# A change to a kernel

A Trainium2 kernel in Tile. Each change is traced through the code before it is run; then its result is given, and at the end why.

## The inputs

From the reference program:

~~~python
kernel_name = 'mk_xattn_seq_d1_seqx_r4_088bf2'
_drawn_inputs = setup_inputs
def setup_inputs(seed: int=0):
    np.random.seed(seed)
    _w = jnp.asarray
    def _rec_inputs():
        import jax
        import jax.numpy as jnp
        _rk = jax.random.key(seed)
        x = -0.000719 + 1.001 * jax.random.normal(jax.random.fold_in(_rk, 1), (8, 112, 320), jnp.float32)
        _lenS = 112 - jax.random.randint(jax.random.fold_in(_rk, 7), (8,), 0, max(1, 112 // 4) + 1, jnp.int32)
        _lenS2 = 375 - jax.random.randint(jax.random.fold_in(_rk, 8), (8,), 0, max(1, 375 // 4) + 1, jnp.int32)
        _ctx_2048P = jax.random.normal(jax.random.fold_in(_rk, 11), (8, 16, 512), jnp.float32)
        _ctx_2048c = jax.random.dirichlet(jax.random.fold_in(_rk, 511), 0.3 * jnp.ones((16,), jnp.float32), (8, 375))
        _ctx_2048t = jnp.einsum('bsk,bkd->bsd', _ctx_2048c, _ctx_2048P)
        _ctx_2048t = _ctx_2048t * jax.lax.rsqrt(jnp.mean(jnp.square(_ctx_2048t)) + 1e-12) * 0.953939
        ctx_2048 = 0.00257118 + 0.99863 * (_ctx_2048t + 0.3 * jax.random.normal(jax.random.fold_in(_rk, 611), (8, 375, 512), jnp.float32))
        fside_S_0 = jax.random.uniform(jax.random.fold_in(_rk, 12), (112,), jnp.float32, 0.0, 0.999706)
        return (x, ctx_2048, fside_S_0)
    x, ctx_2048, fside_S_0 = _rec_inputs()
    def _L0_xattn_setup():
        import jax, jax.numpy as jnp
        import numpy as np
        HEADS = 20
        NUM_TOKENS = 4
        IP_SCALE = 1.0
        SEM_SCALE = 0.5
        RESCALE = 1.0
        EPS = 1e-12
        def _l2norm(x, axis=-1):
            n = jnp.sqrt(jnp.sum(x * x, axis=axis, keepdims=True))
            return x / jnp.maximum(n, EPS)
        key = jax.random.key(seed)
        ks = jax.random.split(key, 10)
        B, S, C = (2, 256, 320)
        T, E = (81, 512)
        inp = {'hidden_states': jax.random.normal(ks[0], (B, S, C), jnp.float32), 'encoder_hidden_states': jax.random.normal(ks[1], (B, T, E), jnp.float32), 'spatial_mask': jax.random.uniform(ks[2], (S,), jnp.float32), 'W_q': jax.random.normal(ks[3], (C, C), jnp.float32) * C ** (-0.5), 'W_k': jax.random.normal(ks[4], (E, C), jnp.float32) * E ** (-0.5), 'W_v': jax.random.normal(ks[5], (E, C), jnp.float32) * E ** (-0.5), 'W_k_ip': jax.random.normal(ks[6], (E, C), jnp.float32) * E ** (-0.5), 'W_v_ip': jax.random.normal(ks[7], (E, C), jnp.float32) * E ** (-0.5), 'W_out': jax.random.normal(ks[8], (C, C), jnp.float32) * C ** (-0.5), 'b_out': jnp.zeros((C,), jnp.float32)}
        return inp
    _L0_xattn_all = _L0_xattn_setup()
    _L0_xattn_in = {k: v for k, v in _L0_xattn_all.items() if k in ('W_q', 'W_k', 'W_v', 'W_k_ip', 'W_v_ip', 'W_out', 'b_out')}
    del _L0_xattn_all
    return {'x': x, 'ctx_2048': ctx_2048, 'fside_S_0': fside_S_0, 'L0_xattn_W_q': _L0_xattn_in['W_q'], 'L0_xattn_W_k': _L0_xattn_in['W_k'], 'L0_xattn_W_v': _L0_xattn_in['W_v'], 'L0_xattn_W_k_ip': _L0_xattn_in['W_k_ip'], 'L0_xattn_W_v_ip': _L0_xattn_in['W_v_ip'], 'L0_xattn_W_out': _L0_xattn_in['W_out'], 'L0_xattn_b_out': _L0_xattn_in['b_out']}
def setup_inputs(seed=0):
    import zlib
    import numpy as np
    out = dict(_drawn_inputs(seed))
    spreads = {'L0_xattn_b_out': (0.0, 0.1)}
    factors = {}
    for name, (base, spread) in spreads.items():
        noise = np.random.default_rng([zlib.crc32(name.encode()), seed]).standard_normal(out[name].shape)
        drawn = base * np.exp(spread * noise) if base else spread * noise
        out[name] = jnp.asarray(drawn.astype(out[name].dtype))
    for name, factor in factors.items():
        out[name] = (out[name] * factor).astype(out[name].dtype)
    return out
~~~

## The kernel

This version passes the check below.

~~~python
from contextlib import ExitStack
import concourse.bass as bass
import concourse.tile as tile
from concourse import mybir
from concourse.masks import make_identity
from concourse._compat import with_exitstack
F32 = mybir.dt.float32
AF = mybir.ActivationFunctionType
ALU = mybir.AluOpType
AX = mybir.AxisListType
HEADS = 20
NIP = 4
SEM_SCALE = 0.5
EPS = 1e-12
@with_exitstack
def kernel_body(
    ctx: ExitStack,
    tc: tile.TileContext,
    x: bass.AP,
    ehs: bass.AP,
    smask: bass.AP,
    w_q: bass.AP,
    w_k: bass.AP,
    w_v: bass.AP,
    w_k_ip: bass.AP,
    w_v_ip: bass.AP,
    w_out: bass.AP,
    b_out: bass.AP,
    out: bass.AP,
):
    nc = tc.nc
    P = 128
    B, S, C = x.shape
    T, E = ehs.shape[1:]
    H = HEADS
    D = C // H
    TT = T - NIP
    NT = (T + P - 1) // P
    TP = NT * P
    NE = E // P
    HC = P // D
    NC = (C + P - 1) // P
    CP = NC * P
    FULL = C // P
    REST = C - FULL * P
    RG = 32
    HN = H * NIP
    VW = NIP + 1 + D
    UW = TT + VW
    UV = UW - D
    SCALE = D ** -0.5
    N = B * NIP
    GROUP = 4
    NG = H // GROUP
    BLK = TP // RG
    QN = P // RG
    WC = [UW - c * P for c in range(NT)]
    GCOL = [sum(WC[:c]) for c in range(NT + 1)]
    GW = GCOL[NT]
    UCOL = QN * GW
    assert (H, D, NC, NT, P) == (20, 16, 3, 3, 128) and RG == 2 * D
    groups = [[i * HC + 2 * a + r for a in range(GROUP)] for i in range(2) for r in range(2)]
    groups.append([2 * HC + a for a in range(GROUP)])
    const = ctx.enter_context(tc.tile_pool(name="const", bufs=1))
    io = ctx.enter_context(tc.tile_pool(name="io", bufs=2))
    work = ctx.enter_context(tc.tile_pool(name="work", bufs=2))
    small = ctx.enter_context(tc.tile_pool(name="small", bufs=3))
    dram = ctx.enter_context(tc.tile_pool(name="dram", bufs=2, space=bass.MemoryType.DRAM))
    ps_qd = ctx.enter_context(tc.tile_pool(name="ps_qd", bufs=4, space=bass.MemoryType.PSUM))
    ps_sc = ctx.enter_context(tc.tile_pool(name="ps_sc", bufs=2, space=bass.MemoryType.PSUM))
    ps_mm = ctx.enter_context(tc.tile_pool(name="ps_mm", bufs=2, space=bass.MemoryType.PSUM))
    def bank(name, spare=False):
        if spare:
            return ps_sc.tile([P, 512], F32, tag="sc", name=name)
        return ps_mm.tile([P, 512], F32, tag="mm", name=name)
    engines = {mybir.EngineType.PE, mybir.EngineType.SP, mybir.EngineType.DVE}
    ctx.enter_context(tc.manual_schedule(engines=engines))
    prologue = ctx.enter_context(ExitStack())
    prologue.enter_context(tc.manual_schedule())
    x_sb = const.tile([S, B, C], F32, tag="x_sb", name="x_sb")
    wq_sb = const.tile([P, NC, CP], F32, tag="wq_sb", name="wq_sb")
    wk_sb = const.tile([P, NE, CP], F32, tag="wk_sb", name="wk_sb")
    wv_sb = const.tile([P, NE, C + REST], F32, tag="wv_sb", name="wv_sb")
    wip = work.tile([P, UCOL], F32, tag="u", name="wip")
    wkip_sb = wip[:, : NE * CP].rearrange("p (e f) -> p e f", f=CP)
    wvip_sb = wip[:, NE * CP : NE * (CP + C)].rearrange("p (e f) -> p e f", f=C)
    wo_sb = const.tile([P, NC, C], F32, tag="wo_sb", name="wo_sb")
    ip_sb = const.tile([N, E], F32, tag="ip_sb", name="ip_sb")
    sm_sb = const.tile([S, 1], F32, tag="sm_sb", name="sm_sb")
    bias_sb = const.tile([S, C], F32, tag="bias_sb", name="bias_sb")
    def load_channels(eng, t, w):
        eng.dma_start(t[:, :FULL, :C], w[: FULL * P, :].rearrange("(i p) f -> p i f", p=P))
        eng.dma_start(t[:REST, FULL, :C], w[FULL * P :, :])
    def load_embed(eng, t, w):
        eng.dma_start(t[:, :, :C], w.rearrange("(e p) f -> p e f", p=P))
    def spread(eng, t):
        v = t[:, :, FULL * P :].rearrange("p k (a r d) -> p k a r d", r=2, d=D)
        for a in (3, 2, 1):
            eng.tensor_copy(v[:, :, a, 0, :], v[:, :, a // 2, a % 2, :])
        eng.memset(v[:, :, :, 1, :], 0.0)
    def load_ctx(b):
        ct = io.tile([P, NT, E], F32, tag="ct", name=f"ct_{b}")
        for c in range(NT):
            rows = min(P, T - c * P)
            some = rows - rows % 16
            nc.sync.dma_start(ct[:some, c, :], ehs[b, c * P : c * P + some, :])
            if some < rows:
                nc.sync.dma_start(ct[some:rows, c, :], ehs[b, c * P + some : c * P + rows, :])
        return ct
    loaded = {0: load_ctx(0)}
    nc.scalar.dma_start(ip_sb, ehs[:, TT:, :])
    wv_in = work.tile([P, BLK, P], F32, tag="xgT", name="wv_in")
    wv_in = wv_in.rearrange("p j k -> p (j k)")[:, : NE * C].rearrange("p (e f) -> p e f", f=C)
    load_embed(nc.sync, wv_in, w_v)
    nc.sync.dma_start(x_sb[:, 0, :], x[0])
    load_channels(nc.sync, wq_sb, w_q)
    load_embed(nc.sync, wk_sb, w_k)
    loaded[1] = load_ctx(1)
    ident = const.tile([P, P], F32, tag="ident", name="ident")
    make_identity(nc, ident)
    nc.gpsimd.memset(wq_sb[REST:, FULL, :], 0.0)
    half = const.tile([P, P], F32, tag="half", name="half")
    nc.gpsimd.memset(half, 1.0)
    for q in range(QN):
        nc.gpsimd.memset(half[q * RG : (q + 1) * RG, q * RG : (q + 1) * RG], 0.5)
    hmask = const.tile([P, HC], F32, tag="hmask", name="hmask")
    nc.vector.tensor_reduce(
        hmask, ident.rearrange("p (h d) -> p h d", d=D), AX.X, ALU.add
    )
    nc.vector.tensor_scalar_mul(hmask, hmask, SCALE)
    emask = const.tile([P, 2], F32, tag="emask", name="emask")
    nc.vector.tensor_reduce(
        emask, hmask.rearrange("p (g r) -> p r g", r=2), AX.X, ALU.add
    )
    ug = const.tile([P, GCOL[NT]], F32, tag="ug", name="ug")
    for c in range(NT):
        nc.gpsimd.memset(ug[:, GCOL[c + 1] - D - 1 : GCOL[c + 1] - D], 1.0)
        nc.gpsimd.memset(ug[:, GCOL[c + 1] - D : GCOL[c + 1]], 0.0)
    NX = 2
    x_ring = []
    for i in range(NX):
        xt = const.tile([P, QN, TP], F32, tag=f"xg_{i}", name=f"xg_{i}")
        nc.gpsimd.memset(xt, 0.0)
        x_ring.append(xt)
    attn_ring = []
    for i in range(2):
        attn_ring.append(const.tile([S, CP], F32, tag=f"attn_{i}", name=f"attn_{i}"))
    k3 = const.tile([P, NT, GROUP, 2, D], F32, tag="k3", name="k3")
    def more_constants():
        nc.gpsimd.memset(k3[:, :, :, 1, :], 0.0)
        nc.gpsimd.memset(wo_sb[REST:, FULL, :], 0.0)
        for at in attn_ring:
            nc.gpsimd.memset(at[:, C:], 0.0)
    ipT = const.tile([P, NE, N], F32, tag="ipT", name="ipT")
    ipnT = const.tile([P, NE, N], F32, tag="ipnT", name="ipnT")
    kip = const.tile([P, NC, N], F32, tag="kip", name="kip")
    kipb = const.tile([P, NC, HC, NIP], F32, tag="kipb", name="kipb")
    vipd = dram.tile([N, C], F32, tag="vipd", name="vipd", bufs=1)
    vipx = dram.tile([2, H, NIP, C], F32, tag="vipx", name="vipx", bufs=1)
    def order_values():
        wv_by = wv_sb[:, :, :C].rearrange("p e (a g d) -> p e a g d", g=NG, d=D)
        for i in range(FULL):
            nc.vector.tensor_copy(
                wv_by[:, :, :, 2 * i : 2 * i + 2, :],
                wv_in[:, :, i * P : (i + 1) * P].rearrange("p e (a r d) -> p e a r d", r=2, d=D),
            )
        nc.vector.tensor_copy(
            wv_by[:, :, :, 2 * FULL, :],
            wv_in[:, :, FULL * P :].rearrange("p e (a d) -> p e a d", d=D),
        )
    def normalised_prompts():
        sq = work.tile([N, E], F32, tag="ipn", name="ipsq", bufs=1)
        ss = small.tile([N, 1], F32, tag="ipss", name="ipss", bufs=1)
        nc.vector.tensor_tensor_reduce(
            out=sq, in0=ip_sb, in1=ip_sb, scale=1.0, scalar=0.0, op0=ALU.mult, op1=ALU.add,
            accum_out=ss,
        )
        nc.vector.tensor_scalar_max(ss, ss, EPS * EPS)
        rn = small.tile([N, 1], F32, tag="iprn", name="iprn", bufs=1)
        nc.scalar.activation(rn, ss, AF.Sqrt)
        nc.vector.reciprocal(rn, rn)
        ipn = work.tile([N, E], F32, tag="ipn", name="ipn", bufs=1)
        nc.vector.tensor_scalar(ipn, ip_sb, rn, 0.5, op0=ALU.mult, op1=ALU.mult)
        yield
        for src, dst, n in ((ipn, ipnT, "n"), (ip_sb, ipT, "r")):
            ps = bank(f"ps_ipT{n}")
            for e in range(NE):
                nc.tensor.transpose(
                    ps[:, e * N : (e + 1) * N], src[:, e * P : (e + 1) * P], ident[:N, :N]
                )
            nc.vector.tensor_copy(
                dst, ps[:, : NE * N].rearrange("p (e n) -> p e n", n=N)
            )
        yield
    def prompt_projections():
        spread(nc.gpsimd, wkip_sb)
        for i in range(NC):
            ps = bank(f"ps_kip{i}")
            for e in range(NE):
                nc.tensor.matmul(
                    ps[:, :N],
                    wkip_sb[:, e, i * P : (i + 1) * P],
                    ipT[:, e, :],
                    start=(e == 0),
                    stop=(e == NE - 1),
                )
            nc.scalar.copy(kip[:, i, :], ps[:, :N])
            nc.vector.tensor_tensor(
                kipb[:, i],
                kip[:, i, :NIP].unsqueeze(1).to_broadcast([P, HC, NIP]),
                hmask.unsqueeze(2).to_broadcast([P, HC, NIP]),
                ALU.mult,
            )
            yield
        ps = bank("ps_vip")
        for e in range(NE):
            nc.tensor.matmul(
                ps[:N, :C], ipT[:, e, :], wvip_sb[:, e, :], start=(e == 0), stop=(e == NE - 1)
            )
        vip = work.tile([N, C], F32, tag="vip", name="vip", bufs=1)
        nc.scalar.copy(vip, ps[:N, :C])
        yield
        nc.sync.dma_start(vipd, vip)
        yield
    queries = {}
    pairs = [[0]] + [list(range(b, min(b + 2, B))) for b in range(1, B, 2)]
    def project_queries(bs):
        n = len(bs)
        xT = work.tile([P, NC, 2 * S], F32, tag="xT", name=f"xT_{bs[0]}", bufs=1)
        qm = work.tile([P, NC, 2, 2 * S], F32, tag="qm", name=f"qm_{bs[0]}", bufs=2)
        qT = const.tile([P, NC, S], F32, tag="qT", name="qT") if bs[0] == 0 else None
        for j, b in enumerate(bs):
            queries[b] = (qT, qm, j)
        nc.gpsimd.memset(xT[REST:, FULL, :], 0.0)
        for i in range(NC):
            cn = min(P, C - i * P)
            if bs[0] == 0:
                ps = ps_qd.tile([P, 512], F32, tag="qd", name=f"ps_x_0_{i}")
            else:
                ps = bank(f"ps_x_{bs[0]}_{i}", spare=bs[0] > 1 and i > 0)
            for j, b in enumerate(bs):
                nc.tensor.transpose(
                    ps[:cn, j * S : (j + 1) * S], x_sb[:, b, i * P : i * P + cn], ident[:S, :S]
                )
            nc.scalar.copy(xT[:cn, i, : n * S], ps[:cn, : n * S])
            yield
        for i in range(NC):
            ps = bank(f"ps_q_{bs[0]}_{i}")
            for j in range(NC):
                nc.tensor.matmul(
                    ps[:, : n * S],
                    wq_sb[:, j, i * P : (i + 1) * P],
                    xT[:, j, : n * S],
                    start=(j == 0),
                    stop=(j == NC - 1),
                )
            for r in range(2 if i < FULL else 1):
                nc.vector.tensor_scalar_mul(
                    qm[:, i, r, : n * S], ps[:, : n * S], emask[:, r : r + 1]
                )
            if qT is not None:
                nc.scalar.copy(qT[:, i, :], ps[:, :S])
            yield
    st = {}
    def load_next(b):
        if 2 <= b < B:
            loaded[b] = load_ctx(b)
    def begin(b):
        s = st[b] = dict(ct=loaded.pop(b))
        s["ctxT"] = work.tile([P, NE, TP], F32, tag="ctxT", name=f"ctxT_{b}")
        nc.gpsimd.memset(s["ctxT"][:, :, T:], 0.0)
        s["kT"] = work.tile([P, NC, T], F32, tag="kT", name=f"kT_{b}")
        s["vext"] = work.tile([P, NT, C + REST], F32, tag="vext", name=f"vext_{b}", bufs=1)
        s["k3"] = k3
        s["vd"] = dram.tile([TP, C], F32, tag="vd", name=f"vd_{b}")
        s["u"] = work.tile([P, UCOL], F32, tag="u", name=f"u_{b}")
        s["vr"] = work.tile([P, BLK, NG, D], F32, tag="vr", name=f"vr_{b}")
        s["ipl"] = work.tile([S, H, NIP], F32, tag="ipl", name=f"ipl_{b}")
        s["ss"] = work.tile([S, H], F32, tag="ss", name=f"ss_{b}")
        s["pvs"] = work.tile([S, H, VW], F32, tag="pvs", name=f"pvs_{b}")
        s["vip"] = work.tile([S, NIP, H, D], F32, tag="vipb", name=f"vip_{b}")
    def region(b, c):
        u = st[b]["u"].rearrange("p (q w) -> p q w", w=GW)
        return u[:, :, GCOL[c] : GCOL[c + 1]]
    def transposed_context(b):
        begin(b)
        s = st[b]
        ct, ctxT = s["ct"], s["ctxT"]
        for c in range(NT):
            rows = min(P, TT - c * P)
            ps = bank(f"ps_c_{b}_{c}", spare=b > 1 and c > 0)
            for e in range(NE):
                nc.tensor.transpose(
                    ps[:, e * P : e * P + rows],
                    ct[:rows, c, e * P : (e + 1) * P],
                    ident[:rows, :rows],
                )
            o = ctxT[:, :, c * P : c * P + rows]
            i = ps.rearrange("p (e t) -> p e t", t=P)[:, :, :rows]
            if c % 2 and b < 1:
                nc.vector.tensor_copy(o, i)
            else:
                nc.scalar.copy(o, i)
            yield
    def awake(n, end=False):
        ps = bank(f"ps_w_{n}", spare=not end)
        for _ in range(n):
            nc.tensor.matmul(ps[:, :P], ident, ident, start=True, stop=True)
    def first_gram():
        ctxT = st[0]["ctxT"]
        banks = []
        for c in range(NT):
            banks.append(ps_qd.tile([P, 512], F32, tag="qd", name=f"ps_g_0_{c}"))
            if c == NT - 1:
                nc.gpsimd.tensor_copy(ctxT[:, :, TT:T], ipnT[:, :, :NIP])
            c0, c1 = c * P, min(c * P + P, T)
            for r in range(c + 1):
                for e in range(NE):
                    nc.tensor.matmul(
                        banks[r][:, c0 - r * P : c1 - r * P],
                        ctxT[:, e, r * P : (r + 1) * P],
                        ctxT[:, e, c0:c1],
                        start=(e == 0),
                        stop=(e == NE - 1),
                    )
                if c == NT - 1:
                    doubled(banks[r], r)
                yield
    def doubled(ps, c):
        t0 = c * P
        k = min(P, TT - t0)
        g = ug[:, GCOL[c] : GCOL[c] + T - t0]
        nc.scalar.mul(g, ps[:, : T - t0], 2.0)
        nc.gpsimd.tensor_tensor(g[:, :k], g[:, :k], half[:, :k], ALU.mult)
    def gram(b):
        ctxT = st[b]["ctxT"]
        nc.gpsimd.tensor_copy(ctxT[:, :, TT:T], ipnT[:, :, b * NIP : (b + 1) * NIP])
        for c in range(NT):
            t0 = c * P
            ps = bank(f"ps_g_{b}_{c}")
            for e in range(NE):
                nc.tensor.matmul(
                    ps[:, : T - t0],
                    ctxT[:, e, t0 : t0 + P],
                    ctxT[:, e, t0:T],
                    start=(e == 0),
                    stop=(e == NE - 1),
                )
            doubled(ps, c)
            yield
    def gram_to_groups(b, blocks):
        for q in blocks:
            for a in range(GROUP):
                nc.sync.dma_start(
                    st[b]["u"][a * RG : (a + 1) * RG, q * GW : (q + 1) * GW],
                    ug[q * RG : (q + 1) * RG, :],
                )
    def keys(b):
        s = st[b]
        if b > 0:
            nc.gpsimd.tensor_copy(s["kT"][:, :, TT:], kip[:, :, b * NIP : (b + 1) * NIP])
        for i in range(NC):
            ps = bank(f"ps_k_{b}_{i}")
            if 0 < b < B - 1 and i == FULL:
                for c in range(NT):
                    rows = min(P, TT - c * P)
                    nc.tensor.transpose(
                        ps[:, c * P : c * P + rows],
                        s["k3"][:rows, c].rearrange("p a r d -> p (a r d)"),
                        ident[:rows, :rows],
                    )
                nc.scalar.copy(s["kT"][:, i, :TT], ps[:, :TT])
                yield
                return
            for e in range(NE):
                nc.tensor.matmul(
                    ps[:, :TT],
                    wk_sb[:, e, i * P : (i + 1) * P],
                    s["ctxT"][:, e, :TT],
                    start=(e == 0),
                    stop=(e == NE - 1),
                )
            nc.scalar.copy(s["kT"][:, i, :TT], ps[:, :TT])
            yield
    def last_keys(b, ps):
        s = st[b]
        for e in range(NE):
            if e == NE // 2:
                yield
            nc.tensor.matmul(
                ps[:, :TT],
                wk_sb[:, e, FULL * P :],
                s["ctxT"][:, e, :TT],
                start=(e == 0),
                stop=(e == NE - 1),
            )
        nc.scalar.copy(s["kT"][:, FULL, :TT], ps[:, :TT])
        yield
    def values(b):
        s = st[b]
        ctxT, vext = s["ctxT"], s["vext"]
        w = C + REST if 0 < b < B - 1 else C
        for c in range(NT):
            ps = bank(f"ps_v_{b}_{c}")
            for e in range(NE):
                nc.tensor.matmul(
                    ps[:, :w],
                    ctxT[:, e, c * P : (c + 1) * P],
                    wv_sb[:, e, :w],
                    start=(e == 0),
                    stop=(e == NE - 1),
                )
            nc.scalar.copy(vext[:, c, :w], ps[:, :w])
            if w > C and c == NT - 1:
                nc.gpsimd.tensor_copy(
                    s["k3"][:, :, :, 0, :],
                    vext[:, :, C:].rearrange("p c (a d) -> p c a d", d=D),
                )
            yield
    def values_to_dram(b, eng, c0=0, c1=NT):
        eng.dma_start(
            st[b]["vd"][c0 * P : c1 * P].rearrange("(c p) x -> p c x", p=P),
            st[b]["vext"][:, c0:c1, :C],
        )
    def values_to_groups(b):
        s = st[b]
        w = NG * D
        for a in range(GROUP):
            nc.sync.dma_start(
                s["vr"][a * RG : (a + 1) * RG].rearrange("p j g d -> p j (g d)"),
                s["vd"][:, a * w : (a + 1) * w].rearrange("(j i) x -> i j x", i=RG),
            )
    def prompt_values(b):
        nc.sync.dma_start(
            st[b]["vip"].rearrange("p n h d -> p (n h d)"),
            vipd[b * NIP : (b + 1) * NIP, :].rearrange("n c -> (n c)").partition_broadcast(S),
        )
    def prompt_values_by_head():
        nc.sync.dma_start(
            vipx,
            vipd[N - 2 * NIP :, :]
            .rearrange("(b n) c -> b n c", n=NIP)
            .unsqueeze(1)
            .to_broadcast([2, H, NIP, C]),
        )
    def load_prompt_values_by_head():
        t = io.tile([P, NT, E], F32, tag="ct", name="bd")
        st[B - 1]["xb"] = t[:S, 2, :C]
        bd = t[:HN, :2, :CP]
        nc.sync.dma_start(bd[:, :, :C], vipx.rearrange("b h n c -> (h n) b c"))
        return bd
    def own_channels(bd):
        nc.gpsimd.memset(bd[:, :, C:], 0.0)
        v = bd[:, :, :C].rearrange("p b (h d) -> p b h d", d=D)
        for sign, base in ((1, 0), (-1, NIP - 1)):
            nc.gpsimd.affine_select(
                out=v,
                in_=v,
                compare_op=ALU.is_ge,
                fill=0.0,
                base=base,
                pattern=[[0, 2], [-sign * NIP, H], [0, D]],
                channel_multiplier=sign,
            )
    def placed(b, g):
        s = st[b]
        for c in range(NT):
            nc.gpsimd.tensor_copy(
                region(b, c)[:, :, UV - c * P :], s["vr"][:, c * QN : (c + 1) * QN, g, :]
            )
    def prompt_logits(b):
        s = st[b]
        qT = queries[b][0]
        ps = bank(f"ps_ip_{b}")
        for i in range(NC):
            heads = slice(0, HC, 1) if i < FULL else slice(0, HC, 2)
            hn = min(HC, H - i * HC)
            nc.tensor.matmul(
                ps[:S, i * HC * NIP : (i * HC + hn) * NIP],
                qT[:, i, :],
                kipb[:, i, heads, :],
                start=True,
                stop=True,
            )
        nc.scalar.copy(s["ipl"], ps[:S, :HN].rearrange("p (h n) -> p h n", n=NIP))
        yield
    def scores(b, g, a, early=False, ps=None):
        s = st[b]
        _, qm, j = queries[b]
        i, r = g // 2, g % 2
        if early and (g + a // 2) % 2:
            ps = ps_qd.tile([P, 512], F32, tag="qd", name=f"ps_s_{b}_{g}_{a}")
        elif ps is None:
            ps = ps_sc.tile([P, 512], F32, tag="sc", name=f"ps_s_{b}_{g}_{a}")
        w = T if b > 0 else TT
        nc.tensor.matmul(
            ps[:S, :w],
            qm[a * RG : (a + 1) * RG, i, r, j * S : (j + 1) * S],
            s["kT"][a * RG : (a + 1) * RG, i, :w],
            start=True,
            stop=True,
        )
        s["sc", g, a] = ps
    def probabilities(b, g, a):
        s = st[b]
        ps = s.pop(("sc", g, a))
        nmx = small.tile([S, 1], F32, tag="nmx", name=f"nmx_{b}_{g}_{a}", bufs=4)
        nc.vector.tensor_reduce(nmx, ps[:S, :TT], AX.X, ALU.max, negate=True)
        if ("p", g) not in s:
            s["p", g] = work.tile([S, GROUP, TT], F32, tag="p", name=f"p_{b}_{g}", bufs=3)
        p = s["p", g][:, a, :]
        nc.scalar.activation(p, ps[:S, :TT], AF.Exp, bias=nmx)
        if b > 0:
            nc.scalar.copy(s["ipl"][:, groups[g][a], :], ps[:S, TT:T])
        xg = x_ring[(b * NG + g) % NX]
        nc.sync.dma_start(
            xg[a * RG : a * RG + S // QN, :, :TT], p
        )
    def transposed(b, g):
        xg = x_ring[(b * NG + g) % NX]
        xT = work.tile([P, BLK, P], F32, tag="xgT", name=f"xgT_{b}_{g}")
        nc.vector.transpose(
            xT.rearrange("p j (k q) -> p q j k", q=QN),
            xg.rearrange("p q (j k) -> p q j k", k=RG),
        )
        st[b]["xT", g] = xT
    def multiplied(b, g):
        s = st[b]
        xT = s.pop(("xT", g))
        banks = []
        for a in range(GROUP):
            if b == B - 1 and g % 2 and g < NG - 1:
                banks.append(bank(f"ps_qd_{b}_{g}_{a}", spare=a > 1))
            else:
                banks.append(ps_qd.tile([P, 512], F32, tag="qd", name=f"ps_qd_{b}_{g}_{a}"))
        for j in range(BLK):
            c, q = j // QN, j % QN
            for a in range(GROUP):
                nc.tensor.matmul(
                    banks[a][:S, j * RG : UW],
                    xT[a * RG : (a + 1) * RG, j, :S],
                    region(b, c)[a * RG : (a + 1) * RG, q, q * RG :],
                    start=(j == 0),
                    stop=(j == BLK - 1),
                )
            yield
        s["qd", g] = banks
    def value_sums(b, g, a0=0):
        s = st[b]
        for h, ps in list(zip(groups[g], s["qd", g]))[a0:]:
            nc.scalar.copy(s["pvs"][:, h, :], ps[:S, TT:UW])
    def shared(b, g, n):
        s = st[b]
        some = list(enumerate(zip(groups[g], s["qd", g])))[:n]
        if b == B - 1:
            t = work.tile([P, NE, TP], F32, tag="ctxT", name=f"shared_{b}_{g}")
            prods = [t[:S, a, :TT] for a, _ in some]
        else:
            t = work.tile([S, NIP, H, D], F32, tag="wv", name=f"shared_{b}_{g}", bufs=1)
            t = t.rearrange("p n h d -> p (n h d)")
            prods = [t[:, a * TP : a * TP + TT] for a, _ in some]
        p = s["p", g]
        for a, (h, ps) in some:
            if b == B - 1:
                nc.scalar.copy(s["pvs"][:, h, :], ps[:S, TT:UW])
            nc.scalar.copy(prods[a], ps[:S, :TT])
        yield
        for a, _ in some:
            nc.gpsimd.tensor_tensor(prods[a], prods[a], p[:, a, :], ALU.mult)
        yield
        for a, (h, _) in some:
            nc.scalar.activation(prods[a], prods[a], AF.Copy, accum_out=s["ss"][:, h : h + 1])
        yield
    def reduced(b, g, a0=0):
        s = st[b]
        for a, (h, ps) in list(enumerate(zip(groups[g], s["qd", g])))[a0:]:
            junk = small.tile([S, TT], F32, tag="junk", name=f"junk_{b}_{h}", bufs=1)
            nc.vector.tensor_tensor_reduce(
                out=junk,
                in0=ps[:S, :TT],
                in1=s["p", g][:, a, :],
                scale=1.0,
                scalar=0.0,
                op0=ALU.mult,
                op1=ALU.add,
                accum_out=s["ss"][:, h : h + 1],
            )
        del s["p", g]
    def with_bias(b):
        nc.gpsimd.tensor_tensor(st[b]["xb"], x_sb[:, b, :], bias_sb, ALU.add)
    def finish(b, heads=(0, H), eng=None, late=False, bd=None):
        s = st[b]
        eng = eng or nc.gpsimd
        h0, h1 = heads
        n = h1 - h0
        part = slice(h0, h1)
        def sm(name):
            return small.tile([S, H], F32, tag=name, name=f"{name}_{b}_{h0}", bufs=1)[:, :n]
        def sm4(name):
            return small.tile([S, H, NIP], F32, tag=name, name=f"{name}_{b}_{h0}", bufs=1)[:, :n]
        def over_ip(t):
            return t.unsqueeze(2).to_broadcast([S, n, NIP])
        pvs = s["pvs"][:, part]
        if not late:
            if "xb" not in s:
                s["xb"] = work.tile([S, C], F32, tag="xb", name=f"xb_{b}", bufs=1)
                with_bias(b)
        z = pvs[:, :, NIP]
        z2 = sm("z2")
        nc.vector.scalar_tensor_tensor(z2, z, EPS * EPS, z, ALU.mult, ALU.mult)
        rn = sm("rn")
        nc.vector.tensor_tensor(rn, s["ss"][:, part], z2, ALU.max)
        zr = sm("zr")
        attn = attn_ring[b % 2]
        ah = attn[:, :C].rearrange("p (h d) -> p h d", d=D)[:, part]
        def divided():
            eng.tensor_tensor(
                ah, pvs[:, :, NIP + 1 :], zr.unsqueeze(2).to_broadcast([S, n, D]), ALU.mult
            )
        if bd is not None:
            nc.vector.reciprocal(zr, z)
            divided()
        yield
        nc.scalar.activation(rn, rn, AF.Sqrt)
        nc.scalar.preload_act_table(AF.Exp)
        if bd is None:
            nc.vector.reciprocal(zr, z)
            divided()
        yield
        nc.vector.reciprocal(rn, rn)
        fu = sm4("fu")
        nc.vector.tensor_tensor(fu, pvs[:, :, :NIP], over_ip(rn), ALU.mult)
        nc.vector.scalar_tensor_tensor(fu, fu, SEM_SCALE, s["ipl"][:, part], ALU.mult, ALU.add)
        mx = sm("mx")
        nc.vector.tensor_reduce(mx, fu, AX.X, ALU.max)
        nc.vector.tensor_tensor(fu, fu, over_ip(mx), ALU.subtract)
        yield
        ex = sm4("ex")
        nc.scalar.activation(ex, fu, AF.Exp)
        yield
        sx = sm("sx")
        nc.vector.tensor_reduce(sx, ex, AX.X, ALU.add)
        rx = sm("rx")
        nc.vector.reciprocal(rx, sx)
        w = sm4("w")
        nc.vector.scalar_tensor_tensor(w, ex, sm_sb, over_ip(rx), ALU.mult, ALU.mult)
        yield
        i0, i1 = h0 * D // P, -(-h1 * D // P)
        if bd is not None:
            ps = bank(f"ps_wT_{b}")
            nc.tensor.transpose(
                ps[: n * NIP, :S], w.rearrange("s h n -> s (h n)"), ident[:S, :S]
            )
            wT = work.tile([P, NE, TP], F32, tag="ctxT", name=f"wT_{b}")[:, 0, :S]
            nc.scalar.copy(wT[: n * NIP], ps[: n * NIP, :S])
            yield
            ps = bank(f"ps_a_{b}_{h0}")
            for i in range(i0, i1):
                o = ps[:, i * S : (i + 1) * S]
                nc.tensor.matmul(
                    o, attn[:, i * P : (i + 1) * P], ident[:S, :S], start=True, stop=False
                )
                nc.tensor.matmul(
                    o,
                    bd[: n * NIP, i * P : (i + 1) * P],
                    wT[: n * NIP],
                    start=False,
                    stop=True,
                )
            aT = work.tile([P, NC, S], F32, tag="aT", name=f"aT_{b}_{h0}")
            nc.scalar.copy(
                aT[:, i0:i1], ps[:, i0 * S : i1 * S].rearrange("p (i s) -> p i s", s=S)
            )
            yield
            s["o"] = bank(f"ps_o_{b}", spare=True)
            for i in range(i0, i1):
                nc.tensor.matmul(
                    s["o"][:S, :C], aT[:, i, :], wo_sb[:, i, :], start=(i == 0), stop=(i == NC - 1)
                )
            if h1 < H:
                yield
                return
            yield
        else:
            yield from prompt_sums_and_projection(
                b, s, eng, part, n, h0, h1, i0, i1, w, attn, ah, late
            )
        ob = work.tile([S, C], F32, tag="ob", name=f"ob_{b}", bufs=1)
        nc.vector.tensor_tensor(ob, s["o"][:S, :C], s["xb"], ALU.add)
        yield
        nc.sync.dma_start(out[b], ob)
        del st[b]
        yield
    def prompt_sums_and_projection(b, s, eng, part, n, h0, h1, i0, i1, w, attn, ah, late):
        wv = work.tile([S, NIP, H, D], F32, tag="wv", name=f"wv_{b}_{h0}", bufs=1)[:, :, :n]
        eng.tensor_tensor(
            wv,
            s["vip"][:, :, part],
            w.rearrange("p h n -> p n h").unsqueeze(3).to_broadcast([S, NIP, n, D]),
            ALU.mult,
        )
        if late:
            ips = small.tile([S, GROUP, D], F32, tag="ips", name=f"ips_{b}", bufs=1)
            nc.vector.tensor_reduce(ips, wv.rearrange("p n h d -> p h d n"), AX.X, ALU.add)
            nc.vector.tensor_tensor(ah, ah, ips, ALU.add)
        else:
            eng.tensor_tensor(wv[:, :2], wv[:, :2], wv[:, 2:], ALU.add)
            eng.tensor_tensor(ah, ah, wv[:, 0], ALU.add)
            eng.tensor_tensor(ah, ah, wv[:, 1], ALU.add)
        yield
        ps = bank(f"ps_a_{b}_{h0}", spare=not late)
        for i in range(i0, i1):
            nc.tensor.transpose(
                ps[:, i * S : (i + 1) * S], attn[:, i * P : (i + 1) * P], ident[:S, :S]
            )
        aT = work.tile([P, NC, S], F32, tag="aT", name=f"aT_{b}_{h0}")
        nc.scalar.copy(
            aT[:, i0:i1], ps[:, i0 * S : i1 * S].rearrange("p (i s) -> p i s", s=S)
        )
        yield
        if not late:
            s["o"] = bank(f"ps_o_{b}")
        ps = s["o"]
        for i in range(i0, i1):
            nc.tensor.matmul(
                ps[:S, :C], aT[:, i, :], wo_sb[:, i, :], start=(i == 0), stop=(i == NC - 1)
            )
        yield
    def drain(*gens):
        for gen in gens:
            for _ in gen:
                pass
    LEAD = 2
    steps = [(b, g) for b in range(B) for g in range(NG)]
    gens = {}
    def run(key, make, pieces=1):
        if key not in gens:
            gens[key] = make()
        for _ in range(pieces):
            next(gens[key], None)
    def between(b, g):
        nb = b + 1
        new = nb < B
        first = [bs for bs in pairs if bs[0] == (nb if b == 0 else nb + 1)]
        rest = [bs for bs in pairs if bs[0] == nb]
        if g == 0:
            if new:
                run(("g", nb), lambda: gram(nb), 3)
            if b == 0:
                run(("pp",), prompt_projections, NC + 1)
            if b > 0 and new:
                run(("f", b - 1), lambda: finish(b - 1))
        if g == 1:
            if new:
                run(("v", nb), lambda: values(nb), 2)
            for bs in first if b == 0 else ():
                run(("q", bs[0]), lambda: project_queries(bs), 3)
        if g == 2 and new:
            run(("v", nb), None)
            run(("k", nb), lambda: keys(nb))
            for bs in first if b == 0 else ():
                run(("q", bs[0]), None)
        if g == 2 and b > 0 and new:
            run(("f", b - 1), None, 2)
        if g == 3:
            if new:
                run(("k", nb), None, 1)
            for bs in first if b > 0 else ():
                run(("q", bs[0]), lambda: project_queries(bs), 3)
            if b == 0:
                run(("t", b), lambda: prompt_logits(b))
            if nb < B - 1:
                run(("k", nb), None, 1)
            if b > 0 and new:
                run(("f", b - 1), None)
            for bs in rest:
                run(("q", bs[0]), None)
        if g == 4:
            if nb + 1 < B:
                run(("c", nb + 1), lambda: transposed_context(nb + 1))
            if b > 0 and new:
                run(("f", b - 1), None, 2)
            if nb + 1 < B:
                run(("c", nb + 1), None, 2)
            for bs in (first if b > 0 else []) + rest:
                run(("q", bs[0]), None)
    prompts = normalised_prompts()
    context = transposed_context(0)
    products = first_gram()
    next(prompts)
    awake(4)
    next(context)
    awake(3)
    next(context)
    next(products)
    next(prompts)
    next(context)
    order_values()
    drain(products)
    gram_to_groups(0, range(QN))
    run(("v", 0), lambda: values(0))
    run(("q", 0), lambda: project_queries(pairs[0]), 3)
    run(("v", 0), None, 2)
    values_to_dram(0, nc.scalar)
    spread(nc.gpsimd, wq_sb)
    nc.gpsimd.tensor_copy(wv_sb[:, :, C:], wk_sb[:, :, FULL * P : C])
    spread(nc.gpsimd, wk_sb)
    run(("q", 0), None)
    run(("k", 0), lambda: keys(0))
    run(("q", 0), None)
    for a in range(GROUP):
        scores(0, 0, a, early=True)
        probabilities(0, 0, a)
    run(("q", 0), None)
    values_to_groups(0)
    for a in range(GROUP):
        scores(0, 1, a, early=True)
        probabilities(0, 1, a)
    load_embed(nc.sync, wkip_sb, w_k_ip)
    load_embed(nc.sync, wvip_sb, w_v_ip)
    nc.sync.dma_start(x_sb[:, 1:5, :], x[1:5].rearrange("b s c -> s b c"))
    load_channels(nc.sync, wo_sb, w_out)
    nc.sync.dma_start(sm_sb, smask.unsqueeze(1))
    nc.sync.dma_start(bias_sb, b_out.partition_broadcast(S))
    nc.sync.dma_start(x_sb[:, 5:, :], x[5:].rearrange("b s c -> s b c"))
    transposed(0, 0)
    placed(0, 0)
    run(("k", 0), None, 2)
    drain(transposed_context(1))
    more_constants()
    prologue.close()
    ctx.enter_context(tc.manual_schedule(engines=engines | {mybir.EngineType.Activation}))
    for n, (b, g) in enumerate(steps[:-NG]):
        coming = steps[n + LEAD]
        for j, _ in enumerate(multiplied(b, g)):
            for a in {0: (2, 3), 6: (0, 1)}.get(j, ()):
                scores(*coming, a)
                if j == 0:
                    probabilities(*coming, a)
            if j == 2:
                transposed(*steps[n + 1])
                if 1 <= g <= 3:
                    gram_to_groups(b + 1, {1: (0,), 2: (2,), 3: (3,)}[g])
                if g in (1, 2) and b > 0:
                    run(("f", b - 1), None)
        value_sums(b, g)
        if g == 2 and b > 0:
            run(("f", b - 1), None)
        for a in (0, 1):
            probabilities(*coming, a)
        if n == len(steps) - NG - 1:
            sums = shared(b, g, GROUP // 2)
            next(sums)
            reduced(b, g, 2)
        else:
            reduced(b, g)
        placed(*steps[n + 1])
        if g == 0 and b > 1:
            run(("f", b - 2), None)
        if g == 0:
            load_next(b + 2)
        elif g == 1:
            gram_to_groups(b + 1, (1,))
        elif g == 3:
            values_to_groups(b + 1)
        if g == 1 and b == 0:
            run(("pp",), None)
        if (b, g) == (B - 3, 1):
            prompt_values_by_head()
        if (b, g) == (B - 2, 1):
            bd = load_prompt_values_by_head()
        if g == NG - 1 and b < B - 2:
            prompt_values(b)
        between(b, g)
        if g == 1:
            values_to_dram(b + 1, nc.sync, 0, 2)
        if g == 2:
            values_to_dram(b + 1, nc.sync, 2)
    ctx.enter_context(
        tc.manual_schedule(
            engines=engines | {mybir.EngineType.Activation, mybir.EngineType.Pool}
        )
    )
    next(sums)
    b = B - 1
    before = ("f", b - 1)
    def coming(g, heads):
        for a in heads:
            if g == 1:
                ps = ps_qd.tile([P, 512], F32, tag="qd", name=f"ps_s_{b}_{g + LEAD}_{a}")
            else:
                ps = bank(f"ps_s_{b}_{g + LEAD}_{a}", spare=a > 1)
            scores(b, g + LEAD, a, ps=ps)
            probabilities(b, g + LEAD, a)
    for g in range(NG):
        if g == 1:
            keys3 = last_keys(b, ps_qd.tile([P, 512], F32, tag="qd", name=f"ps_k_{b}_{FULL}"))
            next(keys3)
            coming(g, (3, 0))
            next(keys3)
            run(before, lambda: finish(b - 1, bd=bd[:, 0]))
        places = {0: {0: (2, 3), 1: (0, 1)}, 1: {0: (1, 2)}, 2: {0: (3, 0), 1: (1, 2)}}.get(g, {})
        for j, _ in enumerate(multiplied(b, g)):
            coming(g, places.get(j, ()))
            if j != 2:
                continue
            if g < LEAD:
                drain(sums)
            if g + 1 < NG:
                transposed(b, g + 1)
            if g == 2:
                run(before, None)
            if g == 3:
                run(before, None)
        ahead = sums
        if g < NG - 1:
            n = GROUP - 1 if g <= LEAD else 1
            sums = shared(b, g, n)
            next(sums)
            reduced(b, g, n)
            if g <= LEAD:
                value_sums(b, g, n)
            placed(b, g + 1)
            next(sums)
        if g == 0:
            own_channels(bd)
            with_bias(b)
            run(("f", b - 2), None)
        if g == 1:
            prompt_values(b)
        if g == 2:
            run(before, None, 2)
            drain(ahead)
            nc.scalar.preload_act_table(AF.Sqrt)
        if g == 3:
            drain(ahead)
            drain(sums)
            value_sums(b, g, n)
            first = finish(b, (0, FULL * HC), bd=bd[:, 1])
            for _ in range(3):
                next(first)
    next(first)
    run(before, None)
    nc.scalar.preload_act_table(AF.Sqrt)
    run(before, None)
    awake(3, end=True)
    run(before, None)
    reduced(b, g)
    value_sums(b, g)
    last = finish(b, (FULL * HC, H), nc.vector, late=True)
    next(last)
    next(first)
    next(last)
    next(first)
    for _ in range(2):
        next(last)
    for _ in range(2):
        next(first)
    for _ in range(4):
        next(last)
    drain(gens[before])
    drain(first)
    drain(last)
_INS = [
    "x",
    "ctx_2048",
    "fside_S_0",
    "L0_xattn_W_q",
    "L0_xattn_W_k",
    "L0_xattn_W_v",
    "L0_xattn_W_k_ip",
    "L0_xattn_W_v_ip",
    "L0_xattn_W_out",
    "L0_xattn_b_out",
]
_OUTS = [((8, 112, 320), "float32")]
def kernel(**inputs):
    import numpy as _np
    import concourse.bacc as _bacc
    import concourse.tile as _tile
    from concourse import mybir as _mybir
    from concourse.bass_utils import run_bass_kernel_spmd as _run
    nc = _bacc.Bacc("TRN2", target_bir_lowering=False, num_devices=1)
    arrays, args = {}, []
    for name in _INS:
        a = _np.ascontiguousarray(inputs[name])
        arrays[f"in_{name}_dram"] = a
        args.append(
            nc.dram_tensor(
                f"in_{name}_dram", a.shape, _mybir.dt.from_np(a.dtype), kind="ExternalInput"
            ).ap()
        )
    for i, (shape, dtype) in enumerate(_OUTS):
        dt = _mybir.dt.from_np(_np.dtype(dtype))
        args.append(nc.dram_tensor(f"out_{i}_dram", shape, dt, kind="ExternalOutput").ap())
    with _tile.TileContext(nc) as tc:
        kernel_body(tc, *args)
    r = _run(nc, [arrays], core_ids=[0])
    got = tuple(r.results[0][f"out_{i}_dram"] for i in range(len(_OUTS)))
    return got[0]
~~~

## The check

Each version is built for the chip and then run in the instruction-level simulator with its race detector on. The run must end, and the outputs must be finite and agree with the reference within bounds. A version can fail by a data race, a semaphore race, a deadlock, NaN or inf, wrong values, a read of memory that it has not written, or a refusal by the build. The simulator fills memory that was never written with NaN and refuses most reads of bytes that still belong to an earlier tile. Tile gives a tile its slot at its first write; tiles of one tag take their slots in the order in which the code first writes them, while other ready work may be reordered; a deadlock over slots is found when the kernel is built. The race detector takes semaphore waits and drains, with what follows from them, as order. Queue order serves between TensorE's matmuls and transposes, except in the row-tile case below; on another engine it does not order a compute instruction's write after an earlier compute instruction's read, whatever the distance. It also counts as data races, when nothing orders them, two engines on one PSUM bank and 32-partition quadrant, reads included; two matmuls from different row tiles of one tiling mode into one bank and quadrant; and two Pool instructions in which different Q7 cores both read or both write the same 16 partitions, the cores being counted from each operand's start partition. A wait on an engine's compute instruction covers its earlier compute instructions. Most reads of SBUF or PSUM bytes last written under another tensor's name are refused, padding included.

## Change 1, to the kernel above

~~~diff
--- before.py
+++ after.py
@@ -571,9 +571,9 @@
         for a, (h, _) in some:
             nc.scalar.activation(prods[a], prods[a], AF.Copy, accum_out=s["ss"][:, h : h + 1])
         yield
-    def reduced(b, g, a0=0):
-        s = st[b]
-        for a, (h, ps) in list(enumerate(zip(groups[g], s["qd", g])))[a0:]:
+    def reduced(b, g, a0=0, a1=GROUP):
+        s = st[b]
+        for a, (h, ps) in list(enumerate(zip(groups[g], s["qd", g])))[a0:a1]:
             junk = small.tile([S, TT], F32, tag="junk", name=f"junk_{b}_{h}", bufs=1)
             nc.vector.tensor_tensor_reduce(
                 out=junk,
@@ -585,12 +585,13 @@
                 op1=ALU.add,
                 accum_out=s["ss"][:, h : h + 1],
             )
-        del s["p", g]
+        if a1 == GROUP:
+            del s["p", g]
     def with_bias(b):
         nc.gpsimd.tensor_tensor(st[b]["xb"], x_sb[:, b, :], bias_sb, ALU.add)
-    def finish(b, heads=(0, H), eng=None, late=False, bd=None):
-        s = st[b]
-        eng = eng or nc.gpsimd
+    def finish(b, heads=(0, H), bd=None):
+        s = st[b]
+        eng = nc.gpsimd
         h0, h1 = heads
         n = h1 - h0
         part = slice(h0, h1)
@@ -601,10 +602,9 @@
         def over_ip(t):
             return t.unsqueeze(2).to_broadcast([S, n, NIP])
         pvs = s["pvs"][:, part]
-        if not late:
-            if "xb" not in s:
-                s["xb"] = work.tile([S, C], F32, tag="xb", name=f"xb_{b}", bufs=1)
-                with_bias(b)
+        if "xb" not in s:
+            s["xb"] = work.tile([S, C], F32, tag="xb", name=f"xb_{b}", bufs=1)
+            with_bias(b)
         z = pvs[:, :, NIP]
         z2 = sm("z2")
         nc.vector.scalar_tensor_tensor(z2, z, EPS * EPS, z, ALU.mult, ALU.mult)
@@ -682,16 +682,14 @@
                 return
             yield
         else:
-            yield from prompt_sums_and_projection(
-                b, s, eng, part, n, h0, h1, i0, i1, w, attn, ah, late
-            )
+            yield from prompt_sums_and_projection(b, s, eng, part, n, h0, i0, i1, w, attn, ah)
         ob = work.tile([S, C], F32, tag="ob", name=f"ob_{b}", bufs=1)
         nc.vector.tensor_tensor(ob, s["o"][:S, :C], s["xb"], ALU.add)
         yield
         nc.sync.dma_start(out[b], ob)
         del st[b]
         yield
-    def prompt_sums_and_projection(b, s, eng, part, n, h0, h1, i0, i1, w, attn, ah, late):
+    def prompt_sums_and_projection(b, s, eng, part, n, h0, i0, i1, w, attn, ah):
         wv = work.tile([S, NIP, H, D], F32, tag="wv", name=f"wv_{b}_{h0}", bufs=1)[:, :, :n]
         eng.tensor_tensor(
             wv,
@@ -699,16 +697,11 @@
             w.rearrange("p h n -> p n h").unsqueeze(3).to_broadcast([S, NIP, n, D]),
             ALU.mult,
         )
-        if late:
-            ips = small.tile([S, GROUP, D], F32, tag="ips", name=f"ips_{b}", bufs=1)
-            nc.vector.tensor_reduce(ips, wv.rearrange("p n h d -> p h d n"), AX.X, ALU.add)
-            nc.vector.tensor_tensor(ah, ah, ips, ALU.add)
-        else:
-            eng.tensor_tensor(wv[:, :2], wv[:, :2], wv[:, 2:], ALU.add)
-            eng.tensor_tensor(ah, ah, wv[:, 0], ALU.add)
-            eng.tensor_tensor(ah, ah, wv[:, 1], ALU.add)
-        yield
-        ps = bank(f"ps_a_{b}_{h0}", spare=not late)
+        eng.tensor_tensor(wv[:, :2], wv[:, :2], wv[:, 2:], ALU.add)
+        eng.tensor_tensor(ah, ah, wv[:, 0], ALU.add)
+        eng.tensor_tensor(ah, ah, wv[:, 1], ALU.add)
+        yield
+        ps = bank(f"ps_a_{b}_{h0}", spare=True)
         for i in range(i0, i1):
             nc.tensor.transpose(
                 ps[:, i * S : (i + 1) * S], attn[:, i * P : (i + 1) * P], ident[:S, :S]
@@ -718,13 +711,91 @@
             aT[:, i0:i1], ps[:, i0 * S : i1 * S].rearrange("p (i s) -> p i s", s=S)
         )
         yield
-        if not late:
-            s["o"] = bank(f"ps_o_{b}")
+        s["o"] = bank(f"ps_o_{b}")
         ps = s["o"]
         for i in range(i0, i1):
             nc.tensor.matmul(
                 ps[:S, :C], aT[:, i, :], wo_sb[:, i, :], start=(i == 0), stop=(i == NC - 1)
             )
+        yield
+    def projected_prompts(bd):
+        k0 = FULL * HC * NIP
+        k = HN - k0
+        ps = bank("ps_bT", spare=True)
+        nc.tensor.matmul(
+            ps[:REST, :k],
+            bd[k0:HN, FULL * P : C],
+            ident[k0:HN, k0:HN],
+            start=True,
+            stop=True,
+        )
+        bT = work.tile([P, NC, S], F32, tag="aT", name="bT")
+        nc.scalar.copy(bT[:REST, 0, :k], ps[:REST, :k])
+        yield
+        ps = bank("ps_bw", spare=True)
+        nc.tensor.matmul(
+            ps[:k, :C], bT[:REST, 0, :k], wo_sb[:REST, FULL, :], start=True, stop=True
+        )
+        bw = work.tile([S, NIP, H, D], F32, tag="wv", name="bw", bufs=1)
+        bw = bw.rearrange("p n h d -> p n (h d)")[:k, 0, :]
+        nc.scalar.copy(bw, ps[:k, :C])
+        st[B - 1]["bw"] = bw
+        yield
+    def last_heads(b):
+        s = st[b]
+        h0, n = FULL * HC, GROUP
+        part = slice(h0, H)
+        def sm(name, *shape):
+            return small.tile([S, n, *shape], F32, tag=f"{name}l", name=f"{name}_last", bufs=1)
+        def over_ip(t):
+            return t.unsqueeze(2).to_broadcast([S, n, NIP])
+        pvs = s["pvs"][:, part]
+        z = pvs[:, :, NIP]
+        z2, rn, zr = sm("z2"), sm("rn"), sm("zr")
+        nc.vector.scalar_tensor_tensor(z2, z, EPS * EPS, z, ALU.mult, ALU.mult)
+        nc.vector.tensor_tensor(rn, s["ss"][:, part], z2, ALU.max)
+        nc.vector.reciprocal(zr, z)
+        attn = attn_ring[b % 2]
+        nc.vector.tensor_tensor(
+            attn[:, :C].rearrange("p (h d) -> p h d", d=D)[:, part],
+            pvs[:, :, NIP + 1 :],
+            zr.unsqueeze(2).to_broadcast([S, n, D]),
+            ALU.mult,
+        )
+        nc.scalar.activation(rn, rn, AF.Sqrt)
+        nc.scalar.preload_act_table(AF.Exp)
+        yield
+        nc.vector.reciprocal(rn, rn)
+        fu, ex, w = sm("fu", NIP), sm("ex", NIP), sm("w", NIP)
+        nc.vector.tensor_tensor(fu, pvs[:, :, :NIP], over_ip(rn), ALU.mult)
+        nc.vector.scalar_tensor_tensor(fu, fu, SEM_SCALE, s["ipl"][:, part], ALU.mult, ALU.add)
+        mx, sx, rx = sm("mx"), sm("sx"), sm("rx")
+        nc.vector.tensor_reduce(mx, fu, AX.X, ALU.max)
+        nc.vector.tensor_tensor(fu, fu, over_ip(mx), ALU.subtract)
+        nc.scalar.activation(ex, fu, AF.Exp)
+        nc.vector.tensor_reduce(sx, ex, AX.X, ALU.add)
+        nc.vector.reciprocal(rx, sx)
+        nc.vector.scalar_tensor_tensor(w, ex, sm_sb, over_ip(rx), ALU.mult, ALU.mult)
+        yield
+        ps = bank(f"ps_a_{b}_{h0}")
+        nc.tensor.transpose(ps[:, :S], attn[:, FULL * P :], ident[:S, :S])
+        aT = work.tile([P, NC, S], F32, tag="aT", name=f"aT_{b}_{h0}")
+        nc.scalar.copy(aT[:, FULL, :], ps[:, :S])
+        nc.tensor.matmul(
+            s["o"][:S, :C], aT[:, FULL, :], wo_sb[:, FULL, :], start=False, stop=False
+        )
+        yield
+        k = n * NIP
+        ps = bank(f"ps_wT_{b}_{h0}")
+        nc.tensor.transpose(ps[:k, :S], w.rearrange("s h n -> s (h n)"), ident[:S, :S])
+        wT = small.tile([S, S], F32, tag="wTl", name="wT_last", bufs=1)
+        nc.scalar.copy(wT[:k], ps[:k, :S])
+        nc.tensor.matmul(s["o"][:S, :C], wT[:k], s["bw"], start=False, stop=True)
+        yield
+        ob = work.tile([S, C], F32, tag="xb", name=f"ob_{b}", bufs=1)
+        nc.vector.tensor_tensor(ob, s["o"][:S, :C], s["xb"], ALU.add)
+        nc.sync.dma_start(out[b], ob)
+        del st[b]
         yield
     def drain(*gens):
         for gen in gens:
@@ -926,8 +997,6 @@
             own_channels(bd)
             with_bias(b)
             run(("f", b - 2), None)
-        if g == 1:
-            prompt_values(b)
         if g == 2:
             run(before, None, 2)
             drain(ahead)
@@ -939,27 +1008,25 @@
             first = finish(b, (0, FULL * HC), bd=bd[:, 1])
             for _ in range(3):
                 next(first)
+    value_sums(b, g)
     next(first)
+    late = projected_prompts(bd[:, 1])
     run(before, None)
+    next(late)
+    run(before, None)
+    next(late)
+    reduced(b, g, 0, 1)
+    next(first)
+    next(first)
     nc.scalar.preload_act_table(AF.Sqrt)
     run(before, None)
-    awake(3, end=True)
-    run(before, None)
-    reduced(b, g)
-    value_sums(b, g)
-    last = finish(b, (FULL * HC, H), nc.vector, late=True)
+    reduced(b, g, 1)
+    next(first)
+    last = last_heads(b)
     next(last)
     next(first)
     next(last)
-    next(first)
-    for _ in range(2):
-        next(last)
-    for _ in range(2):
-        next(first)
-    for _ in range(4):
-        next(last)
     drain(gens[before])
-    drain(first)
     drain(last)
 _INS = [
     "x",
~~~

### Trace

1. The diff, in order.
 - `reduced` gains `a1`; `del s["p", g]` runs only when `a1 == GROUP`.
 - `finish` loses `eng` and `late`; `eng` is always Pool, and the `xb` test is unconditional.
 - `prompt_sums_and_projection` keeps only its old non-late form; tag `ips` disappears.
 - `projected_prompts` is new: two `sc` banks, an `aT` tile `bT`, a `wv` tile `bw`.
 - `last_heads` is new: small tags `z2l rnl zrl ful exl wl mxl sxl rxl wTl`, two `mm` banks, one `aT`, and `ob` under tag `xb`.
 - `prompt_values(b)` for batch 7 goes.
 - The tail is reordered and `awake(3, end=True)` goes.

2. `reduced` split. For g=4, `reduced(b, g, 0, 1)` handles a=0 and keeps `p`. Then `reduced(b, g, 1)` handles a=1..3 and deletes it. Each of the four `ss` columns 16..19 is written once, before `last_heads` reads `s["ss"][:, part]`. `value_sums(b, g)` now comes first, so Act reads the qd banks before DVE does. Both are tile reads of one bank, and Tile serialises two engines on a bank. Closed.

3. Generator counts. `finish` with `bd` yields: 1 divide, 2 sqrt, 3 fu, 4 exp, 5 w, 6 wT, 7 aT, 8 output matmuls, 9 ob, 10 DMA.
 - `before` has taken 1 at g=1, 2 at g=2 j=2, then 3 and 4, and 5 at g=3 j=2. The tail takes 6, 7 and 8, and `drain(gens[before])` takes 9 and 10.
 - `first` takes 1–3 at g=3, then 4, then 5 and 6, then 7, then 8. That is eight steps in all, so `s["o"]` is made and holds i=0 (`start=True`) and i=1 (`stop` false).
 - `late` takes both its pieces, so `bw` exists.
 - `last` takes pieces 1 and 2, and the drain takes 3 to 5. Leaving `first` undrained loses nothing, because after the eighth yield only `return` follows.

4. `projected_prompts` shapes. k0 = 2·8·4 = 64 and k = 80−64 = 16. The stationary operand `bd[64:80, 256:320]` and the moving operand `ident[64:80, 64:80]` both start at partition 64 with K=16. 64 is one of the start partitions the Trainium skill's TensorE page names for row tiles. The output is 64×16, the transpose of those rows. Next, `bT[:64, 0, :16]` against `wo_sb[:64, 2, :]` gives 16×320. Operands are SBUF and outputs PSUM, and 320 fp32 fit a bank.

5. Is the algebra the same? The row of `bd` is h·4+n, and `own_channels` leaves in rows 64..79 only channels 256..319 of heads 16..19. `w` flattened `(h n)` has the same order. So wᵀ-rows times `bw` equals (prompt sum) times `W_out` for those channels. The attention part uses `attn[:, 256:384]`. Columns 320..383 are zeroed by `more_constants`, and `wo_sb[REST:, FULL]` is zero too. `bias` and `x` come from `s["xb"]`, set in `load_prompt_values_by_head` and filled by `with_bias(b)`. The sum is complete.

6. Unwritten reads. `s["vip"]` for batch 7 is now never written. Its only reader was the non-`bd` path, which no batch 7 call takes; batch 6 is already in that position. `wT[:16]`, `bw` of 16 rows and `bT[:64, 0, :16]` are written over exactly the ranges read. `aT[:, FULL, :]` is written on all 128 partitions. Nothing is left unwritten here.

7. Slots of `aT` (2). Code order is bT, aT_6, aT_7_0, aT_7_16. bT and aT_6 take the slots of batches 4 and 5. Finish 5 reaches its tenth yield at g=0 of the last batch, so both are free. aT_7_0 needs bT's reader, the `ps_bw` matmul, issued earlier. aT_7_16 needs `before`'s eighth piece, also earlier. No cycle.

8. Slots of `wv` (1). The preceding holder is `shared_6_4`, whose generator is drained at g=0 j=2, so `bw` enters freely. `xb` (1): ob_7 needs xb_6 to be released by ob_6's addition, which is in `drain(gens[before])`, ahead of `drain(last)`. `ctxT`: wT_6 and wT_7 follow shared_7_2 and shared_7_3, both drained at g=3. The untagged-`l` small tiles (`w`, `ex`, `fu`) of `first` each follow the last read by `before`: w_7 is written after piece 6 of `before`. Closed by that order.

9. PSUM `sc` (2). `ps_qd_7_3_2` and `_3` hold both until `reduced(b, 3, 1)` and `value_sums(b, 3, 1)`, which precede the tail. Then come bT, bw, o_6 and o_7. o_6 needs the bT copy and o_7 the bw copy, both issued before. `mm`: wT_6, a_6, wT_7, a_7_0, a_7_16 and wT_7_16 each have their Act copy following directly. All engines run in code order now, and no wait points forward.

10. Does accumulation in `s["o"]` survive? Matmuls between piece 8 and `last_heads` go to `mm` banks, so no `start` clears this bank. Then i=2 has `start=False` and K=128, and the `bw` matmul has K=16 from row 0. Could the smaller row tile overtake the K=128 write? The K=16 matmul waits on Act's `wT` copy, which waits on the `w` transpose, issued on PE after the K=128 matmul. That wait covers earlier PE instructions, and matmuls complete in program order by the skill's TensorE page. Likewise, the K=16 tile at row 64 writes `ps_bT` alone, after the former holder's readers.

11. Attn: DVE writes columns 256..319 while the PE transposes of `first` read 0..255. These are disjoint, and Tile tracks the tile. DVE operands all start at partition 0, and `ob` takes one PSUM input.

12. Space. Small tags add roughly 830 bytes and drop 256. A sum of the tags comes to about 205,000 bytes before the change against about 212,800, so about 7 KiB remain.

13. Names. No call still passes `late` or `awake(..., end=True)`, and no call of `finish` passes `eng`. `bw` is stored before `del st[b]`, and `gens[before]` exists.

14. Forecast. No race, cycle or missing write was found. The riskiest access is the K=16 accumulation of `s["bw"]` into `s["o"]`, closed by `nc.scalar.copy(wT[:k], ps[:k, :S])`, whose source is transposed after the K=128 matmul. A pass is expected.

Verdict before the run: it passes the check (chance of passing: 86 in 100).

### Result

The version passed the check. It also gave the right result on a Trainium2 chip.

## Why change 1 passed

A near version deadlocked:

~~~text
DeadlockException: Deadlock detected!
Tile bw_5570 (needed by I-5571, InstTensorCopy from kernel.py::740) is waiting for a slot of tag 'xb' of pool 'work' (bufs=1); all of that tag's slots are held by xb_6_5187.
If the tiles on a line above must be live at the same time, raise bufs= for their tag or give some of them another tag.
  line 1061, in kernel: with _tile.TileContext(nc) as tc:
~~~

From that version to this one:

~~~diff
--- before.py
+++ after.py
@@ -737,7 +737,8 @@
             ps[:k, :C], bT[:REST, 0, :k], wo_sb[:REST, FULL, :], start=True, stop=True
         )
-        bw = work.tile([S, C], F32, tag="xb", name="bw", bufs=1)
-        nc.scalar.copy(bw[:k], ps[:k, :C])
-        st[B - 1]["bw"] = bw[:k]
+        bw = work.tile([S, NIP, H, D], F32, tag="wv", name="bw", bufs=1)
+        bw = bw.rearrange("p n h d -> p n (h d)")[:k, 0, :]
+        nc.scalar.copy(bw, ps[:k, :C])
+        st[B - 1]["bw"] = bw
         yield
     def last_heads(b):
@@ -792,5 +793,5 @@
         nc.tensor.matmul(s["o"][:S, :C], wT[:k], s["bw"], start=False, stop=True)
         yield
-        ob = work.tile([S, C], F32, tag="ob", name=f"ob_{b}", bufs=1)
+        ob = work.tile([S, C], F32, tag="xb", name=f"ob_{b}", bufs=1)
         nc.vector.tensor_tensor(ob, s["o"][:S, :C], s["xb"], ALU.add)
         nc.sync.dma_start(out[b], ob)
@@ -1025,6 +1026,7 @@
     next(last)
     next(first)
+    next(last)
+    drain(gens[before])
     drain(last)
-    drain(gens[before])
 _INS = [
     "x",
~~~

The easiest place to break was a borrowed one-slot tag. `bw` is first written by `nc.scalar.copy(bw, ps[:k, :C])`, before `drain(gens[before])`. In this version it borrows `wv`, whose previous holder `shared_6_4` was finished by `drain(sums)` in the last batch's g=0.

The near version borrowed `xb` instead. There `xb_6` is still live: its last reader is `nc.vector.tensor_tensor(ob, s["o"][:S, :C], s["xb"], ALU.add)`, piece 9 of `before`, issued only in `drain(gens[before])`. The message names exactly that pair: `bw_5570` waits for `xb_6_5187`. The likely closure of the cycle is Act's and DVE's manual code order. `last_heads` puts its Act square root behind the `bw` copy, and DVE's `nc.vector.reciprocal(rn, rn)` waits on that root. The addition that frees `xb_6` comes later still on DVE.

This version gives `xb` to `ob_7`, and moves `drain(gens[before])` ahead of `drain(last)`, so `xb_6` is read before `ob_7` needs its slot. With the old drain order that choice would likely wait the same way (not run).

The rule comes from the message: a tile waits for a slot of its tag while every slot is held.

The trace in hindsight. The forecast was right. Step 8 decided it: `wv` is free because `shared_6_4` was drained, and `ob_7` gets `xb` only after ob_6's addition; the near version's message confirms that `xb_6` is held until late. Recounted and correct: ten pieces of `before` (five before the tail, 6 to 8 in it, 9 and 10 in the drain), eight of `first`, five of `last`, finish 5's tenth yield, and a space sum of 205,088 bytes before the change. The pass settles step 9's slot order and step 10's mixed K=128 and K=16 accumulation in the simulator; the separate chip run settles the right result there.

To carry over. When a new tile borrows a one-slot tag in manually ordered code, find the previous holder's last reader and check that it is issued before the new tile's first write, on every engine whose order lies between them.
